# A change to a kernel

A Trainium2 kernel in raw Bass. Each change is traced through the code before it is run; then its result is given, and at the end why.

## The inputs

The reference program's inputs, by name, type and shape:

~~~text
x: float32 [8, 512, 1024]
cond_2048: float32 [8, 1024]
L0_cond_Wq: float32 [16, 512, 32]
L0_cond_Wk: float32 [16, 512, 32]
L0_cond_Wv: float32 [16, 512, 32]
L0_cond_Wo: float32 [512, 512]
L1_cond_coupling: float32 [1024, 1024]
L1_cond_bias: float32 [1024]
~~~

## The kernel

This version passes the check below.

~~~python
import concourse.bass as bass
from concourse import mybir
from contextlib import ExitStack
F32 = mybir.dt.float32
F16 = mybir.dt.float16
I32 = mybir.dt.int32
ALU = mybir.AluOpType
ACT = mybir.ActivationFunctionType
AX = mybir.AxisListType
P = 128
B = 8
T = 512
N = 1024
NC = N // P
KT = T // P
DK = 32
VROW = 2 * DK
COLS = NC * B
BANK = 512
NBANK = 8
HALVES = N // BANK
TILES = BANK // P
MASKED = -1e30
DT, EPS, ALPHA, BETA, CLAMP = 0.01, 0.08, 0.7, 0.8, 20.0
SHIFT = ALPHA / BETA
STAGES = 4
STEPS = T
RISE = DT / 2 * EPS
STEP = [DT / 2, DT / 2, DT, DT / 6]
THIRD = 5592405 / 2 ** 24
G1 = [1 - BETA * RISE, 1.0, 0.0]
G2 = [1 - BETA * RISE * G1[0], -BETA * RISE * G1[1], 1.0]
G3 = [1 - 2 * BETA * RISE * G2[0], -2 * BETA * RISE * G2[1], -2 * BETA * RISE * G2[2]]
P_SUM = [(k == 0) + 2 * G1[k] + 2 * G2[k] + G3[k] for k in range(3)]
Q_SUM = [-DT * RISE * G2[0], 1 - DT * RISE * G2[1], 2 - DT * RISE * G2[2]]
CHUNKS = [(0, 1), (1, 3), (3, 6), (6, 8)]
NCH = len(CHUNKS)
ORDER = [(0, 2), (0, 0), (0, 1), (1, 2), (1, 3), (1, 0), (1, 1), (2, 0), (2, 1), (3, 0), (3, 1), (3, 2),
         (2, 2), (0, 3), (3, 3), (2, 3)]
PARTS = 2
MOVING = 32
PE_STAGES = 2
UNROLLED = 2
TANH_SCALE = 4096.0
COUP_EXP = 14
DRIVE_LOADS = 8
MATRICES = 4
FILLED = MATRICES + 8
STORE_STEPS = 32
def build(nc, x, x_pt, cond, cond_p, wq, wk, wv, wo, coupling_t, bias_p, out_pt):
    ctx = ExitStack()
    with ctx:
        def sb(name, shape, dt=F32):
            return ctx.enter_context(nc.sbuf_tensor(name, shape, dt))
        def sem(name):
            return ctx.enter_context(nc.semaphore(name))
        drive = sb("drive", [P, T + 2, COLS])
        steps = drive[:, 1:1 + T, :]
        drive_cols = drive[:, :, :].rearrange("p t c -> p (t c)")
        coup = sb("coup", [P, NC, PARTS, N], F16)
        tanh_parts = sb("tanh_parts", [P, 2, NC, MOVING], F16)
        xb = sb("xb", [P, KT, N])
        w_qkv = sb("w_qkv", [P, KT, 3 * DK])
        q_aug = sb("q_aug", [P, N])
        k_aug = sb("k_aug", [P, N])
        head_t = sb("head_t", [P, BANK])
        wo_sum = sb("wo_sum", [P, T])
        mask_v = sb("mask_v", [P, N])
        mask_bc = mask_v[0:DK + 1, :]
        v_t = mask_v[VROW:VROW + DK, :]
        v_sb = sb("v_sb", [P, NC, DK])
        probs = sb("probs", [P, 2, N])
        probs_t = sb("probs_t", [P, NC, BANK])
        neg_max = sb("neg_max", [P, NC])
        row_sum = sb("row_sum", [P, NC])
        inv_sum = sb("inv_sum", [P, NC])
        row_scale = sb("row_scale", [P, NC])
        ident = sb("ident", [P, P])
        stack = sb("stack", [P, P // DK, DK])
        stack_sum = sb("stack_sum", [P, DK])
        ones_row = sb("ones_row", [1, P])
        col_max = sb("col_max", [P, NC])
        all_max = sb("all_max", [P, 1])
        top = sb("top", [1, 1])
        power = sb("power", [P, 1])
        inv_power = sb("inv_power", [P, 1])
        coup_scale = sb("coup_scale", [P, 1])
        cond_sb = sb("cond_sb", [P, NC, B])
        bias_sb = sb("bias_sb", [P, NC])
        step_scale = sb("step_scale", [P, STAGES])
        states = iter(range(0, KT * N, COLS))
        def state():
            first = next(states)
            return xb[:, :, :].rearrange("p c n -> p (c n)")[:, first:first + COLS]
        q_st = [state() for s in range(STAGES)]
        q_raw = state()
        half_sum = state()
        tanh_sb = state()
        square = state()
        square0 = state()
        cubic = state()
        base = state()
        z = state()
        z2 = state()
        z3 = state()
        p_st = state()
        p_raw = state()
        bias_b = state()
        drive_b = state()
        drive_p = state()
        g0 = state()
        y = state()
        y_less = state()
        q_share = state()
        rise = [state() for k in (1, 2)]
        q_sum = [state() for k in range(3)]
        p_sum = [state() for k in range(4)]
        z_rest = state()
        ps = ctx.enter_context(nc.psum_tensor("ps", [P, NBANK, BANK], F32))
        score_ps = [ps[:, 0:2, :].rearrange("p a n -> p (a n)"), ps[:, 2:4, :].rearrange("p a n -> p (a n)")]
        turn_ps = [ps[:, 4, :], ps[:, 5, :]]
        head_ps = ps[:, 6, :]
        out_ps = [ps[:, 7, :], ps[:, 6, :]]
        qkv_ps = score_ps[0]
        small_ps = ps[:, 7, :]
        coup_loaded = [sem(f"coup_loaded{c}") for c in range(NC)]
        consts_loaded = sem("consts_loaded")
        wo_loaded = sem("wo_loaded")
        drive_loaded = sem("drive_loaded")
        x_loaded = sem("x_loaded")
        mask_loaded = sem("mask_loaded")
        stored = sem("stored")
        pool_ready = sem("pool_ready")
        stack_ready = sem("stack_ready")
        wo_summed = sem("wo_summed")
        wo_ready = sem("wo_ready")
        maxes_ready = sem("maxes_ready")
        max_turned = sem("max_turned")
        top_ready = sem("top_ready")
        max_spread = sem("max_spread")
        scale_ready = sem("scale_ready")
        coup_high = sem("coup_high")
        coup_low = sem("coup_low")
        setup = sem("setup")
        qkv_done = sem("qkv_done")
        q_ready = sem("q_ready")
        k_ready = sem("k_ready")
        v_copied = sem("v_copied")
        mask_row_ready = sem("mask_row_ready")
        v_turned = sem("v_turned")
        v_ready = sem("v_ready")
        scores_done = sem("scores_done")
        max_ready = sem("max_ready")
        probs_ready = sem("probs_ready")
        turned = [sem("turned0"), sem("turned1")]
        turned_copied = [sem("turned_copied0"), sem("turned_copied1")]
        head_done = sem("head_done")
        head_ready = sem("head_ready")
        inv_ready = sem("inv_ready")
        row_scale_ready = sem("row_scale_ready")
        out_done = sem("out_done")
        out_added = sem("out_added")
        product_done = [sem(f"product_done{j}") for j in range(NCH)]
        half_ready = [sem(f"half_ready{j}") for j in range(NCH)]
        q_next = [sem(f"q_next{j}") for j in range(NCH)]
        tanh_ready = [sem(f"tanh_ready{j}") for j in range(NCH)]
        high_ready = [sem(f"high_ready{j}") for j in range(NCH)]
        parts_ready = [sem(f"parts_ready{j}") for j in range(NCH)]
        square_ready = sem("square_ready")
        cubic_ready = sem("cubic_ready")
        base_ready = sem("base_ready")
        p_ready = sem("p_ready")
        q_share_ready = sem("q_share_ready")
        clipped = sem("clipped")
        square0_ready = sem("square0_ready")
        traced = sem("traced")
        drive_p_ready = sem("drive_p_ready")
        def cols(t, blocks):
            return t[:, B * blocks[0]:B * blocks[1]]
        def by_block(t, blocks):
            return cols(t, blocks).rearrange("p (c b) -> p c b", b=B)
        def product(stage, j, part):
            w = CHUNKS[j][1] - CHUNKS[j][0]
            return ps[:, NCH * (stage % 2) + j, 0:w * MOVING].rearrange(
                "p (c m) -> p c m", m=MOVING)[:, :, B * part:B * (part + 1)]
        def tanh_part(parity, j, part):
            return tanh_parts[:, parity, CHUNKS[j][0]:CHUNKS[j][1], B * part:B * (part + 1)]
        def coup_stage(c):
            first = T - (NC - c) * N // COLS
            return steps[:, first:first + N // COLS, :].rearrange("p t c -> p (t c)")
        def wait_if_any(engine, semaphore, count):
            if not (isinstance(count, int) and count == 0):
                engine.wait_ge(semaphore, count)
        block = ctx.enter_context(nc.Block())
        @block.sync
        def _(sp):
            for i, w in enumerate((wq, wk, wv)):
                sp.dma_start(w_qkv[:, :, DK * i:DK * (i + 1)],
                             w.rearrange("(c p) d -> p c d", p=P)).then_inc(consts_loaded, 16)
            sp.dma_start(cond_sb[:, :, :], cond_p).then_inc(consts_loaded, 16)
            sp.dma_start(bias_sb[:, :], bias_p).then_inc(consts_loaded, 16)
            def load(b):
                wait_if_any(sp, qkv_done, b)
                sp.dma_start(xb[:, :, :], x[bass.ds(b, 1), :, :].rearrange("o (c p) n -> p (o c) n", p=P))\
                  .then_inc(x_loaded, 16)
                wait_if_any(sp, k_ready, b)
                wait_if_any(sp, mask_row_ready, b)
                sp.dma_start(mask_bc[:, :], cond[bass.ds(b, 1), :].broadcast_to([DK + 1, N]))\
                  .then_inc(mask_loaded, 16)
            load(0)
            for c in range(NC):
                sp.dma_start(coup_stage(c), coupling_t[P * c:P * (c + 1), :]).then_inc(coup_loaded[c], 16)
            for i in range(DRIVE_LOADS):
                if i == DRIVE_LOADS - DRIVE_LOADS // 4:
                    sp.wait_ge(coup_high, NC)
                    sp.wait_ge(coup_low, NC)
                s = slice(i * T // DRIVE_LOADS, (i + 1) * T // DRIVE_LOADS)
                sp.dma_start(steps[:, s, :], x_pt[:, s, :]).then_inc(drive_loaded, 16)
            with sp.Fori(1, B) as b:
                load(b)
            with sp.Fori(0, T // STORE_STEPS) as i:
                sp.wait_ge(traced, i * STORE_STEPS + (1 + STORE_STEPS))
                sp.dma_start(out_pt[:, bass.ds(i * STORE_STEPS, STORE_STEPS), :],
                             steps[:, bass.ds(i * STORE_STEPS, STORE_STEPS), :]).then_inc(stored, 16)
            sp.wait_ge(stored, 16 * (T // STORE_STEPS))
        @block.gpsimd
        def _(pool):
            nc.gpsimd.memset(ident[:, :], 0.0).then_inc(pool_ready, 1)
            pool.wait_ge(pool_ready, 1)
            nc.gpsimd.memset(stack[:, :, :], 0.0).then_inc(pool_ready, 1)
            pool.wait_ge(pool_ready, 2)
            nc.gpsimd.affine_select(out=ident[:, :], in_=ident[:, :], compare_op=ALU.not_equal, fill=1.0,
                                    base=0, pattern=[[-1, P]], channel_multiplier=1).then_inc(pool_ready, 1)
            pool.wait_ge(pool_ready, 3)
            nc.gpsimd.affine_select(out=stack[:, :, :], in_=stack[:, :, :], compare_op=ALU.not_equal,
                                    fill=1.0, base=0, pattern=[[-DK, P // DK], [-1, DK]],
                                    channel_multiplier=1).then_inc(pool_ready, 1)
            fills = [(wo_sum[:, :], 0.0), (ones_row[:, :], 1.0), (head_t[:, :], 0.0),
                     (q_aug[:, :], 0.0), (k_aug[:, :], 0.0), (q_aug[DK:DK + 1, :], 1.0),
                     (drive[:, 0, :], 0.0), (drive[:, 1 + T, :], 0.0)]
            for i, (buffer, value) in enumerate(fills):
                pool.wait_ge(pool_ready, 4 + i)
                nc.gpsimd.memset(buffer, value).then_inc(pool_ready, 1)
        @block.scalar
        def _(act):
            act.dma_start(probs[:, :, :].rearrange("p a (c n) -> p (a c) n", n=T),
                          wo.rearrange("(c p) n -> p c n", p=P)).then_inc(wo_loaded, 16)
            def copy_turned(b, t):
                act.wait_ge(turned[1], b * NC + (t + 1))
                q0 = P * (t % TILES)
                if t % TILES == 0:
                    wait_if_any(act, head_done, b * HALVES + t // TILES)
                nc.scalar.activation(probs_t[:, 4:8, q0:q0 + P],
                                     turn_ps[1].rearrange("p (k q) -> p k q", q=P), ACT.Copy)\
                  .then_inc(turned_copied[1], 1)
            def copy_q_v(b):
                act.wait_ge(qkv_done, b + 1)
                nc.scalar.activation(q_aug[0:DK, :], qkv_ps[0:DK, :], ACT.Copy).then_inc(q_ready, 1)
                nc.scalar.activation(v_t[:, :], qkv_ps[2 * DK:3 * DK, :], ACT.Copy).then_inc(v_copied, 1)
            def copy_head(b, half):
                act.wait_ge(head_done, b * HALVES + (half + 1))
                wait_if_any(act, out_done, b * NC + TILES * half)
                nc.scalar.activation(head_t[0:DK, :], head_ps[0:DK, :], ACT.Copy).then_inc(head_ready, 1)
            def attend(b, more):
                for t in range(NC):
                    act.wait_ge(max_ready, b * NC + (t + 1))
                    if t < 2:
                        wait_if_any(act, turned[1], b * NC)
                    else:
                        act.wait_ge(turned[1], b * NC + (t - 1))
                    nc.scalar.activation(probs[:, t % 2, :], score_ps[t % 2], ACT.Exp,
                                         bias=neg_max[:, t:t + 1],
                                         accum_out=row_sum[:, t:t + 1]).then_inc(probs_ready, 1)
                    if t == TILES + 1:
                        copy_head(b, 0)
                    if t >= 1:
                        copy_turned(b, t - 1)
                if more:
                    copy_q_v(b + 1)
                copy_turned(b, NC - 1)
                copy_head(b, 1)
            act.wait_ge(pool_ready, FILLED)
            copy_q_v(0)
            act.wait_ge(scale_ready, 1)
            for c in range(NC):
                nc.scalar.activation(coup[:, c, 0, :], coup_stage(c), ACT.Copy,
                                     scale=coup_scale[:, 0:1]).then_inc(coup_high, 1)
            attend(0, True)
            with act.Fori(1, B - 1) as b:
                attend(b, True)
            attend(B - 1, False)
            def tanh(q, j, count):
                act.wait_ge(q_next[j], count)
                nc.scalar.activation(cols(tanh_sb, CHUNKS[j]), cols(q, CHUNKS[j]), ACT.Tanh)\
                  .then_inc(tanh_ready[j], 1)
            def split_high(parity, j, count):
                act.wait_ge(tanh_ready[j], count)
                nc.scalar.activation(tanh_part(parity, j, 0), by_block(tanh_sb, CHUNKS[j]), ACT.Copy,
                                     scale=TANH_SCALE).then_inc(high_ready[j], 1)
            for j in range(NCH):
                tanh(q_st[0], j, 1)
                split_high(0, j, 1)
            with act.Fori(1, 1 + STAGES * STEPS, STAGES * UNROLLED) as now:
                for u in range(STAGES * UNROLLED):
                    s, parity = u % STAGES, (u + 1) % 2
                    made = act.snap(now + 1)
                    q = q_st[s + 1] if s + 1 < STAGES else q_raw
                    tanh(q, 0, made)
                    tanh(q, 1, made)
                    split_high(parity, 0, made)
                    split_high(parity, 1, made)
                    tanh(q, 2, made)
                    split_high(parity, 2, made)
                    tanh(q, 3, made)
                    if s + 1 < STAGES:
                        nc.scalar.activation(square[:, :], q_st[s + 1][:, :], ACT.Square)\
                          .then_inc(square_ready, 2 if s == 0 else 1)
                    split_high(parity, 3, made)
                    if s == 0:
                        nc.scalar.activation(q_share[:, :], q_st[0][:, :], ACT.Copy, scale=1 - THIRD)\
                          .then_inc(q_share_ready, STAGES)
                    now = made
        @block.tensor
        def _(pe):
            pe.wait_ge(stack_ready, 1)
            pe.wait_ge(wo_loaded, 16)
            wo_rows = probs[:, :, :].rearrange("p a (c n) -> p (a c) n", n=T)
            for c in range(KT):
                last = nc.tensor.matmul(head_ps[0:DK, :], stack_sum[:, :], wo_rows[:, c, :],
                                        start=(c == 0), stop=(c == KT - 1))
            last.then_inc(wo_summed, 1)
            def scores(b, t):
                if t == 1:
                    wait_if_any(pe, probs_ready, b * NC)
                if t >= 2:
                    pe.wait_ge(probs_ready, b * NC + (t - 1))
                for h in range(HALVES):
                    last = nc.tensor.matmul(score_ps[t % 2][:, BANK * h:BANK * (h + 1)],
                                            q_aug[:, P * t:P * (t + 1)], k_aug[:, BANK * h:BANK * (h + 1)],
                                            start=True, stop=True)
                last.then_inc(scores_done, 1)
            def turn(b, t):
                pe.wait_ge(probs_ready, b * NC + (t + 1))
                for h in range(2):
                    if t == 0 and h == 0:
                        pe.wait_ge(v_ready, b + 1)
                    elif t == 0:
                        wait_if_any(pe, turned_copied[h], b * NC)
                    else:
                        pe.wait_ge(turned_copied[h], b * NC + t)
                    for k in range(4):
                        kb = 4 * h + k
                        last = nc.tensor.transpose(turn_ps[h][:, P * k:P * (k + 1)],
                                                   probs[:, t % 2, P * kb:P * (kb + 1)], ident[:, :])
                    last.then_inc(turned[h], 1)
            def head(b, half):
                for h in range(2):
                    pe.wait_ge(turned_copied[h], b * NC + TILES * (half + 1))
                if half == 0:
                    wait_if_any(pe, out_added, b * NC)
                else:
                    pe.wait_ge(out_added, b * NC + TILES)
                for k in range(NC):
                    last = nc.tensor.matmul(head_ps[0:DK, :], v_sb[:, k, :], probs_t[:, k, :],
                                            start=(k == 0), stop=(k == NC - 1))
                last.then_inc(head_done, 1)
            def output(b, t):
                pe.wait_ge(head_ready, b * HALVES + (t // TILES + 1))
                if t % TILES >= 2:
                    pe.wait_ge(out_added, b * NC + (t - 1))
                q0 = P * (t % TILES)
                nc.tensor.matmul(out_ps[t % 2], head_t[:, q0:q0 + P], wo_sum[:, :], start=True, stop=True)\
                  .then_inc(out_done, 1)
            def project(b):
                pe.wait_ge(x_loaded, b * 16 + 16)
                if not isinstance(b, int) or b > 0:
                    pe.wait_ge(probs_ready, b * NC - 1)
                for h in range(HALVES):
                    for c in range(KT):
                        last = nc.tensor.matmul(qkv_ps[0:3 * DK, BANK * h:BANK * (h + 1)], w_qkv[:, c, :],
                                                xb[:, c, BANK * h:BANK * (h + 1)],
                                                start=(c == 0), stop=(c == KT - 1))
                last.then_inc(qkv_done, 1)
            def attend(b, more):
                pe.wait_ge(v_copied, b + 1)
                wait_if_any(pe, turned_copied[0], b * NC)
                pe.wait_ge(q_ready, b + 1)
                pe.wait_ge(k_ready, b + 1)
                pe.wait_ge(mask_row_ready, b + 1)
                scores(b, 0)
                for c in range(NC):
                    last = nc.tensor.transpose(turn_ps[0][:, DK * c:DK * (c + 1)],
                                               v_t[:, P * c:P * (c + 1)],
                                               ident[VROW:VROW + DK, VROW:VROW + DK])
                last.then_inc(v_turned, 1)
                for t in range(1, NC):
                    scores(b, t)
                    if t == TILES + 1:
                        head(b, 0)
                    turn(b, t - 1)
                    if t > TILES + 1:
                        output(b, t - TILES - 2)
                if more:
                    project(b + 1)
                turn(b, NC - 1)
                for t in range(2, TILES):
                    output(b, t)
                head(b, 1)
                for t in range(TILES, NC):
                    output(b, t)
            pe.wait_ge(consts_loaded, 16 * 5)
            project(0)
            pe.wait_ge(maxes_ready, 2)
            pe.wait_ge(pool_ready, FILLED)
            nc.tensor.transpose(small_ps[0:1, 0:P], all_max[:, :], ident[:, :]).then_inc(max_turned, 1)
            pe.wait_ge(top_ready, 1)
            nc.tensor.matmul(small_ps[:, 0:1], ones_row[:, :], top[:, :], start=True, stop=True)\
              .then_inc(max_spread, 1)
            pe.wait_ge(wo_ready, 1)
            attend(0, True)
            with pe.Fori(1, B - 1) as b:
                attend(b, True)
            attend(B - 1, False)
            with pe.Fori(1, 1 + STAGES * STEPS, PE_STAGES) as now:
                for s in range(PE_STAGES):
                    begun = [False] * NCH
                    seen = [False] * NCH
                    left = [NCH] * NCH
                    for place, (kj, j) in enumerate(ORDER):
                        if not seen[kj]:
                            pe.wait_ge(parts_ready[kj], now)
                            seen[kj] = True
                        left[j] -= 1
                        n0, n1 = CHUNKS[j]
                        for n in range(n0, n1):
                            col = MOVING * (n - n0)
                            for k in range(*CHUNKS[kj]):
                                for part in range(PARTS):
                                    last = nc.tensor.matmul(
                                        ps[:, NCH * (s % 2) + j, col:col + MOVING],
                                        coup[:, k, part, P * n:P * (n + 1)],
                                        tanh_parts[:, s % 2, k, :],
                                        start=not begun[j],
                                        stop=(left[j] == 0 and k == CHUNKS[kj][1] - 1 and part == PARTS - 1),
                                        skip_group_check=True)
                                    begun[j] = True
                        if left[j] == 0:
                            last.then_inc(product_done[j], 1)
                        if place == len(ORDER) // 2:
                            after = pe.snap(now + 1)
                    now = after
        @block.vector
        def _(dve):
            V = nc.vector
            def axpy(out, a, factor, c, op1=ALU.add):
                return V.scalar_tensor_tensor(out=out, in0=a, scalar=factor, in1=c, op0=ALU.mult, op1=op1)
            dve.wait_ge(pool_ready, MATRICES)
            V.tensor_reduce(stack_sum[:, :], stack[:, :, :].rearrange("p i d -> p d i"), AX.X, ALU.add)\
             .then_inc(stack_ready, 1)
            dve.wait_ge(wo_summed, 1)
            dve.wait_ge(pool_ready, MATRICES + 1)
            V.tensor_copy(wo_sum[0:DK, :], head_ps[0:DK, :]).then_inc(wo_ready, 1)
            def row_max(b, t):
                dve.wait_ge(scores_done, b * NC + (t + 1))
                V.tensor_reduce(neg_max[:, t:t + 1], score_ps[t % 2], AX.X, ALU.max, negate=True)\
                 .then_inc(max_ready, 1)
            def copy_turned_low(b, t):
                dve.wait_ge(turned[0], b * NC + (t + 1))
                q0 = P * (t % TILES)
                if t % TILES == 0:
                    wait_if_any(dve, head_done, b * HALVES + t // TILES)
                V.tensor_copy(probs_t[:, 0:4, q0:q0 + P], turn_ps[0].rearrange("p (k q) -> p k q", q=P))\
                 .then_inc(turned_copied[0], 1)
            def scale_rows(b, half):
                r = slice(TILES * half, TILES * (half + 1))
                dve.wait_ge(probs_ready, b * NC + TILES * (half + 1))
                V.reciprocal(inv_sum[:, r], row_sum[:, r]).then_inc(inv_ready, 1)
                dve.wait_ge(inv_ready, b * HALVES + (half + 1))
                V.tensor_tensor(row_scale[:, r].rearrange("p (c o) -> p c o", o=1),
                                inv_sum[:, r].rearrange("p (c o) -> p c o", o=1),
                                cond_sb[:, r, bass.ds(b, 1)], ALU.mult).then_inc(row_scale_ready, 1)
            def add_output(b, t):
                dve.wait_ge(out_done, b * NC + (t + 1))
                dve.wait_ge(row_scale_ready, b * HALVES + (t // TILES + 1))
                column = steps[:, :, bass.ds(b + B * t, 1)].rearrange("p t o -> p (t o)")
                axpy(column, out_ps[t % 2], row_scale[:, t:t + 1], column).then_inc(out_added, 1)
            dve.wait_ge(consts_loaded, 16 * 5)
            dve.wait_ge(pool_ready, FILLED)
            def scale_k(b):
                dve.wait_ge(qkv_done, b + 1)
                dve.wait_ge(mask_loaded, b * 16 + 16)
                axpy(k_aug[0:DK, :], qkv_ps[DK:2 * DK, :], DK ** -0.5, mask_bc[0:DK, :], ALU.mult)\
                    .then_inc(k_ready, 1)
                V.tensor_scalar(k_aug[DK:DK + 1, :], mask_bc[DK:DK + 1, :], -MASKED, MASKED, ALU.mult, ALU.add)\
                 .then_inc(mask_row_ready, 1)
            def attend(b, more):
                dve.wait_ge(v_turned, b + 1)
                V.tensor_copy(v_sb[:, :, :].rearrange("p c d -> p (c d)"), turn_ps[0][:, 0:NC * DK])\
                 .then_inc(v_ready, 1)
                for t in range(NC):
                    row_max(b, t)
                    if t >= 1:
                        copy_turned_low(b, t - 1)
                    if t == TILES + 1:
                        scale_rows(b, 0)
                    if t > TILES + 1:
                        if isinstance(b, int) and b == 0:
                            dve.wait_ge(drive_loaded, 16 * DRIVE_LOADS)
                        add_output(b, t - TILES - 2)
                if more:
                    scale_k(b + 1)
                copy_turned_low(b, NC - 1)
                for t in range(2, TILES):
                    add_output(b, t)
                scale_rows(b, 1)
                for t in range(TILES, NC):
                    add_output(b, t)
            for c in range(NC):
                dve.wait_ge(coup_loaded[c], 16)
                last = V.tensor_reduce(col_max[:, c:c + 1], coup_stage(c), AX.X, ALU.max,
                                       apply_absolute_value=True)
            last.then_inc(maxes_ready, 1)
            dve.wait_ge(maxes_ready, 1)
            V.tensor_reduce(all_max[:, :], col_max[:, :], AX.X, ALU.max).then_inc(maxes_ready, 1)
            scale_k(0)
            dve.wait_ge(max_turned, 1)
            V.tensor_reduce(top[:, :], small_ps[0:1, 0:P], AX.X, ALU.max).then_inc(top_ready, 1)
            dve.wait_ge(max_spread, 1)
            V.tensor_scalar(all_max[:, :], small_ps[:, 0:1], 2.0 ** -100, 2.0 ** 100, ALU.max, ALU.min)\
             .then_inc(setup, 1)
            dve.wait_ge(setup, 1)
            V.tensor_scalar(power[:, :].bitcast(I32), all_max[:, :].bitcast(I32), 0x7f800000, None,
                            ALU.bitwise_and).then_inc(setup, 1)
            dve.wait_ge(setup, 2)
            V.reciprocal(inv_power[:, :], power[:, :]).then_inc(setup, 1)
            dve.wait_ge(setup, 3)
            V.tensor_scalar(coup_scale[:, :], inv_power[:, :], 2.0 ** COUP_EXP, None, ALU.mult)\
             .then_inc(scale_ready, 1)
            for s in range(STAGES):
                last = V.tensor_scalar(step_scale[:, s:s + 1], power[:, :], 2.0 ** -COUP_EXP,
                                       STEP[s] / TANH_SCALE, ALU.mult, ALU.mult)
            last.then_inc(setup, 1)
            dve.wait_ge(scale_ready, 1)
            for c in range(NC):
                dve.wait_ge(coup_high, c + 1)
                V.scalar_tensor_tensor(out=coup[:, c, 1, :], in0=coup_stage(c), scalar=coup_scale[:, 0:1],
                                       in1=coup[:, c, 0, :], op0=ALU.mult, op1=ALU.subtract)\
                 .then_inc(coup_low, 1)
            attend(0, True)
            with dve.Fori(1, B - 1) as b:
                attend(b, True)
            attend(B - 1, False)
            V.memset(tanh_parts[:, :, :, :], 0.0)
            V.tensor_copy(q_st[0][:, :], cond_sb[:, :, :].rearrange("p c b -> p (c b)"))
            V.tensor_scalar(p_st[:, :], cond_sb[:, :, :].rearrange("p c b -> p (c b)"), -SHIFT, None, ALU.add)
            V.memset(z[:, :], 0.0).then_inc(setup, 1)
            dve.wait_ge(setup, 5)
            for c in range(NC):
                last = V.tensor_scalar(cols(bias_b, (c, c + 1)), cols(z, (c, c + 1)), bias_sb[:, c:c + 1],
                                       -SHIFT, ALU.add, ALU.add)
            last.then_inc(setup, 1)
            dve.wait_ge(setup, 6)
            for j in range(NCH):
                V.engine_nop().then_inc(q_next[j], 1)
            V.tensor_tensor(drive_b[:, :], steps[:, 0, :], bias_b[:, :], ALU.add).then_inc(setup, 1)
            dve.wait_ge(setup, 7)
            V.tensor_tensor(drive_p[:, :], drive_b[:, :], p_st[:, :], ALU.subtract)\
             .then_inc(drive_p_ready, 1)
            def add_high(s, j, now):
                if j == 0:
                    dve.wait_ge(base_ready, now)
                dve.wait_ge(product_done[j], now)
                axpy(by_block(half_sum, CHUNKS[j]), product(s, j, 0), step_scale[:, s:s + 1],
                     by_block(base, CHUNKS[j])).then_inc(half_ready[j], 1)
            def add_low(s, j, now):
                dve.wait_ge(half_ready[j], now)
                out = q_st[s + 1] if s + 1 < STAGES else q_raw
                axpy(by_block(out, CHUNKS[j]), product(s, j, 1), step_scale[:, s:s + 1],
                     by_block(half_sum, CHUNKS[j])).then_inc(q_next[j], 1)
            def split_low(parity, j, made):
                dve.wait_ge(high_ready[j], made)
                axpy(tanh_part(parity, j, 1), by_block(tanh_sb, CHUNKS[j]), TANH_SCALE,
                     tanh_part(parity, j, 0), ALU.subtract).then_inc(parts_ready[j], 1)
            def cubic_of(stage, count):
                dve.wait_ge(square_ready if stage else square0_ready, count)
                V.scalar_tensor_tensor(out=cubic[:, :], in0=(square if stage else square0)[:, :], scalar=-3.0,
                                       in1=q_st[stage][:, :], op0=ALU.add, op1=ALU.mult)\
                 .then_inc(cubic_ready, 1)
            def base_of(stage, made):
                dve.wait_ge(cubic_ready, made)
                axpy(base[:, :], cubic[:, :], -STEP[stage] / 3, [z, z2, z3, z][stage][:, :])\
                    .then_inc(base_ready, 1)
            def z_of_first():
                axpy(z[:, :], drive_p[:, :], DT / 2, q_st[0][:, :])
            def z_of_second():
                axpy(z2[:, :], g0[:, :], -DT / 2 * RISE, z[:, :])
            def y_of():
                axpy(y[:, :], drive_p[:, :], DT, q_st[0][:, :])
            def y_less_g0():
                axpy(y_less[:, :], g0[:, :], -DT * RISE * G1[0], y[:, :])
            def z_of_third():
                axpy(z3[:, :], rise[0][:, :], -DT * RISE * G1[1], y_less[:, :])
            def rise_of(stage):
                V.tensor_tensor(rise[stage - 1][:, :], q_st[stage][:, :], q_st[0][:, :], ALU.subtract)
            def q_sum_g0():
                axpy(q_sum[0][:, :], g0[:, :], Q_SUM[0] / (DT / 2), drive_p[:, :])
            def q_sum_r1():
                axpy(q_sum[1][:, :], q_sum[0][:, :], DT / 2 / Q_SUM[1], rise[0][:, :])
            def q_sum_r2():
                axpy(q_sum[2][:, :], rise[1][:, :], Q_SUM[2] / Q_SUM[1], q_sum[1][:, :])
            def z_without_last(now):
                dve.wait_ge(q_share_ready, now)
                axpy(z_rest[:, :], q_sum[2][:, :], THIRD * Q_SUM[1], q_share[:, :])
            def z_of_last(made):
                dve.wait_ge(q_next[NCH - 1], made)
                axpy(z[:, :], q_st[3][:, :], THIRD, z_rest[:, :])
            def g0_of():
                axpy(g0[:, :], p_st[:, :], -BETA, q_st[0][:, :])
            def p_sum_g0():
                axpy(p_sum[0][:, :], g0[:, :], P_SUM[0], q_st[0][:, :], ALU.subtract)
            def p_sum_r(k):
                axpy(p_sum[k][:, :], rise[k - 1][:, :], P_SUM[k], p_sum[k - 1][:, :])
            def p_sum_q3():
                V.tensor_tensor(p_sum[3][:, :], p_sum[2][:, :], q_st[3][:, :], ALU.add)
            def p_next():
                axpy(p_raw[:, :], p_sum[3][:, :], DT / 6 * EPS, p_st[:, :])
            def clip_p():
                V.tensor_scalar(p_st[:, :], p_raw[:, :], -CLAMP - SHIFT, CLAMP - SHIFT, ALU.max, ALU.min)\
                 .then_inc(p_ready, STAGES)
            def look_ahead(at):
                V.tensor_tensor(drive_b[:, :], drive_cols[:, bass.ds(at, COLS)], bias_b[:, :], ALU.add)
            def drive_less_p(now):
                dve.wait_ge(p_ready, now)
                V.tensor_tensor(drive_p[:, :], drive_b[:, :], p_st[:, :], ALU.subtract)
            def clip_q(made):
                dve.wait_ge(q_next[NCH - 1], made)
                V.tensor_scalar(q_st[0][:, :], q_raw[:, :], -CLAMP, CLAMP, ALU.max, ALU.min)\
                 .then_inc(clipped, 1)
            def square_of_clipped(steps_done):
                dve.wait_ge(clipped, steps_done)
                V.tensor_tensor(square0[:, :], q_st[0][:, :], q_st[0][:, :], ALU.mult)\
                 .then_inc(square0_ready, 1)
            def trace(at):
                at = drive_cols[:, bass.ds(at, COLS)]
                V.tensor_tensor(at, at, q_st[0][:, :], ALU.add).then_inc(traced, 1)
            dve.wait_ge(drive_p_ready, 1)
            z_of_first()
            V.tensor_tensor(square0[:, :], q_st[0][:, :], q_st[0][:, :], ALU.mult).then_inc(setup, 1)
            for j in range(NCH):
                split_low(0, j, 1)
            dve.wait_ge(setup, 8)
            V.scalar_tensor_tensor(out=cubic[:, :], in0=square0[:, :], scalar=-3.0, in1=q_st[0][:, :],
                                   op0=ALU.add, op1=ALU.mult).then_inc(cubic_ready, 1)
            base_of(0, 1)
            def stage(s, now):
                parity = (s + 1) % 2
                if s == 2:
                    rise_of(2)
                if s == 3:
                    p_sum_q3()
                add_high(s, 0, now)
                add_high(s, 1, now)
                add_low(s, 0, now)
                add_low(s, 1, now)
                if s == 0:
                    g0_of()
                    y_of()
                if s == 1:
                    rise_of(1)
                    p_sum_g0()
                if s == 2:
                    q_sum_r2()
                    p_sum_r(2)
                if s == 3:
                    p_next()
                    look_ahead((now + STAGES) * (COLS // STAGES))
                made = after(now)
                add_high(s, 2, now)
                split_low(parity, 0, made)
                split_low(parity, 1, made)
                add_low(s, 2, now)
                add_high(s, 3, now)
                if s == 0:
                    z_of_second()
                if s == 1:
                    z_of_third()
                if s == 2:
                    z_without_last(now)
                if s == 3:
                    clip_p()
                    steps_done = steps_until(now)
                add_low(s, 3, now)
                if s == 0:
                    y_less_g0()
                if s == 1:
                    q_sum_r1()
                if s == 2:
                    trace((now - 3) * (COLS // STAGES))
                if s == 3:
                    drive_less_p(now)
                    clip_q(made)
                split_low(parity, 2, made)
                if s == 0:
                    q_sum_g0()
                if s == 1:
                    p_sum_r(1)
                if s == 2:
                    z_of_last(made)
                if s == 3:
                    square_of_clipped(steps_done)
                    z_of_first()
                    split_low(parity, 3, made)
                    cubic_of(0, steps_done)
                else:
                    cubic_of(s + 1, made)
                    split_low(parity, 3, made)
                base_of((s + 1) % STAGES, made)
                return made
            def after(now):
                return now + 1 if isinstance(now, int) else dve.snap(now + 1)
            def steps_until(now):
                return now // STAGES if isinstance(now, int) else dve.snap(now >> 2)
            order = [(s + 1) % STAGES for s in range(STAGES)] * UNROLLED
            stage(0, 1)
            with dve.Fori(2, 2 + STAGES * (STEPS - UNROLLED), STAGES * UNROLLED) as now:
                for s in order:
                    now = stage(s, now)
            now = 2 + STAGES * (STEPS - UNROLLED)
            for s in order[:-1]:
                now = stage(s, now)
            trace(STEPS * COLS)
def kernel(x, cond_2048, L0_cond_Wq, L0_cond_Wk, L0_cond_Wv, L0_cond_Wo, L1_cond_coupling, L1_cond_bias):
    import numpy as np
    import concourse.bacc as bacc
    from concourse.bass_utils import run_bass_kernel_spmd
    x, cond, coupling, bias = (np.asarray(a) for a in (x, cond_2048, L1_cond_coupling, L1_cond_bias))
    arrays = {
        "x": x,
        "x_pt": x.reshape(B, T, NC, P).transpose(3, 1, 2, 0).reshape(P, T, COLS),
        "cond": cond,
        "cond_p": cond.reshape(B, NC, P).transpose(2, 1, 0),
        "wq": np.asarray(L0_cond_Wq)[1],
        "wk": np.asarray(L0_cond_Wk)[1],
        "wv": np.asarray(L0_cond_Wv)[1],
        "wo": np.asarray(L0_cond_Wo),
        "coupling_t": coupling.T,
        "bias_p": bias.reshape(NC, P).T,
    }
    arrays = {k: np.ascontiguousarray(a) for k, a in arrays.items()}
    nc = bacc.Bacc("TRN2", target_bir_lowering=False, num_devices=1,
                   dynamic_dma_scratch_size=1024)
    args = [nc.dram_tensor(f"in_{k}", a.shape, mybir.dt.from_np(a.dtype), kind="ExternalInput").ap()
            for k, a in arrays.items()]
    out = nc.dram_tensor("out_pt", (P, T, COLS), F32, kind="ExternalOutput").ap()
    build(nc, *args, out)
    r = run_bass_kernel_spmd(nc, [{f"in_{k}": a for k, a in arrays.items()}], core_ids=[0])
    got = np.asarray(r.results[0]["out_pt"])
    return np.ascontiguousarray(got.reshape(P, T, NC, B).transpose(3, 1, 2, 0).reshape(B, T, N))
~~~

## The check

Each version is built for the chip and then run in the instruction-level simulator with its race detector on. The run must end, and the outputs must be finite and agree with the reference within bounds. A version can fail by a data race, a semaphore race, a deadlock, NaN or inf, wrong values, a read of memory that it has not written, or a refusal by the build. The simulator fills memory that was never written with NaN and refuses most reads of bytes that still belong to an earlier tile.

## Change 1, to the kernel above

~~~diff
--- before.py
+++ after.py
@@ -33,12 +33,13 @@
 G3 = [1 - 2 * BETA * RISE * G2[0], -2 * BETA * RISE * G2[1], -2 * BETA * RISE * G2[2]]
 P_SUM = [(k == 0) + 2 * G1[k] + 2 * G2[k] + G3[k] for k in range(3)]
 Q_SUM = [-DT * RISE * G2[0], 1 - DT * RISE * G2[1], 2 - DT * RISE * G2[2]]
-CHUNKS = [(0, 1), (1, 3), (3, 6), (6, 8)]
+CHUNKS = [(0, 3), (3, 8)]
 NCH = len(CHUNKS)
-ORDER = [(0, 2), (0, 0), (0, 1), (1, 2), (1, 3), (1, 0), (1, 1), (2, 0), (2, 1), (3, 0), (3, 1), (3, 2),
-         (2, 2), (0, 3), (3, 3), (2, 3)]
+ORDER = [(0, 0), (0, 1), (1, 0), (1, 1)]
 PARTS = 2
-MOVING = 32
+SQ = 32
+STRIPS = P // SQ
+ROWS = PARTS * B
 PE_STAGES = 2
 UNROLLED = 2
 TANH_SCALE = 4096.0
@@ -57,8 +58,9 @@
         drive = sb("drive", [P, T + 2, COLS])
         steps = drive[:, 1:1 + T, :]
         drive_cols = drive[:, :, :].rearrange("p t c -> p (t c)")
-        coup = sb("coup", [P, NC, PARTS, N], F16)
-        tanh_parts = sb("tanh_parts", [P, 2, NC, MOVING], F16)
+        coup = sb("coup", [P, NC, PARTS, STRIPS, NC, SQ], F16)
+        tanh_parts = sb("tanh_parts", [P, 2, NC, ROWS], F16)
+        turned_sums = sb("turned_sums", [P, NC, SQ])
         xb = sb("xb", [P, KT, N])
         w_qkv = sb("w_qkv", [P, KT, 3 * DK])
         q_aug = sb("q_aug", [P, N])
@@ -161,6 +163,7 @@
         out_done = sem("out_done")
         out_added = sem("out_added")
         product_done = [sem(f"product_done{j}") for j in range(NCH)]
+        product_turned = [sem(f"product_turned{j}") for j in range(NCH)]
         half_ready = [sem(f"half_ready{j}") for j in range(NCH)]
         q_next = [sem(f"q_next{j}") for j in range(NCH)]
         tanh_ready = [sem(f"tanh_ready{j}") for j in range(NCH)]
@@ -179,15 +182,18 @@
             return t[:, B * blocks[0]:B * blocks[1]]
         def by_block(t, blocks):
             return cols(t, blocks).rearrange("p (c b) -> p c b", b=B)
-        def product(stage, j, part):
+        def product(stage, j):
             w = CHUNKS[j][1] - CHUNKS[j][0]
-            return ps[:, NCH * (stage % 2) + j, 0:w * MOVING].rearrange(
-                "p (c m) -> p c m", m=MOVING)[:, :, B * part:B * (part + 1)]
+            return ps[:, NCH * (stage % 2) + j, 0:w * SQ]
+        def turned_sum(j, part):
+            return turned_sums[:, CHUNKS[j][0]:CHUNKS[j][1], B * part:B * (part + 1)]
         def tanh_part(parity, j, part):
             return tanh_parts[:, parity, CHUNKS[j][0]:CHUNKS[j][1], B * part:B * (part + 1)]
         def coup_stage(c):
             first = T - (NC - c) * N // COLS
             return steps[:, first:first + N // COLS, :].rearrange("p t c -> p (t c)")
+        def coup_strip(c, g):
+            return coup_stage(c).rearrange("p (c g i) -> p g c i", g=STRIPS, i=SQ)[:, g, :, :]
         def wait_if_any(engine, semaphore, count):
             if not (isinstance(count, int) and count == 0):
                 engine.wait_ge(semaphore, count)
@@ -283,8 +289,10 @@
             copy_q_v(0)
             act.wait_ge(scale_ready, 1)
             for c in range(NC):
-                nc.scalar.activation(coup[:, c, 0, :], coup_stage(c), ACT.Copy,
-                                     scale=coup_scale[:, 0:1]).then_inc(coup_high, 1)
+                for g in range(STRIPS):
+                    last = nc.scalar.activation(coup[:, c, 0, g, :, :], coup_strip(c, g), ACT.Copy,
+                                                scale=coup_scale[:, 0:1])
+                last.then_inc(coup_high, 1)
             attend(0, True)
             with act.Fori(1, B - 1) as b:
                 attend(b, True)
@@ -305,17 +313,12 @@
                     s, parity = u % STAGES, (u + 1) % 2
                     made = act.snap(now + 1)
                     q = q_st[s + 1] if s + 1 < STAGES else q_raw
-                    tanh(q, 0, made)
-                    tanh(q, 1, made)
-                    split_high(parity, 0, made)
-                    split_high(parity, 1, made)
-                    tanh(q, 2, made)
-                    split_high(parity, 2, made)
-                    tanh(q, 3, made)
+                    for j in range(NCH):
+                        tanh(q, j, made)
+                        split_high(parity, j, made)
                     if s + 1 < STAGES:
                         nc.scalar.activation(square[:, :], q_st[s + 1][:, :], ACT.Square)\
                           .then_inc(square_ready, 2 if s == 0 else 1)
-                    split_high(parity, 3, made)
                     if s == 0:
                         nc.scalar.activation(q_share[:, :], q_st[0][:, :], ACT.Copy, scale=1 - THIRD)\
                           .then_inc(q_share_ready, STAGES)
@@ -432,18 +435,17 @@
                             seen[kj] = True
                         left[j] -= 1
                         n0, n1 = CHUNKS[j]
-                        for n in range(n0, n1):
-                            col = MOVING * (n - n0)
-                            for k in range(*CHUNKS[kj]):
-                                for part in range(PARTS):
+                        for k in range(*CHUNKS[kj]):
+                            for part in range(PARTS):
+                                for g in range(STRIPS):
                                     last = nc.tensor.matmul(
-                                        ps[:, NCH * (s % 2) + j, col:col + MOVING],
-                                        coup[:, k, part, P * n:P * (n + 1)],
+                                        product(s, j)[SQ * g:SQ * g + ROWS, :],
                                         tanh_parts[:, s % 2, k, :],
+                                        coup[:, k, part, g, n0:n1, :].rearrange("p c i -> p (c i)"),
                                         start=not begun[j],
                                         stop=(left[j] == 0 and k == CHUNKS[kj][1] - 1 and part == PARTS - 1),
-                                        skip_group_check=True)
-                                    begun[j] = True
+                                        tile_position=(0, SQ * g), skip_group_check=True)
+                                begun[j] = True
                         if left[j] == 0:
                             last.then_inc(product_done[j], 1)
                         if place == len(ORDER) // 2:
@@ -543,14 +545,16 @@
             dve.wait_ge(scale_ready, 1)
             for c in range(NC):
                 dve.wait_ge(coup_high, c + 1)
-                V.scalar_tensor_tensor(out=coup[:, c, 1, :], in0=coup_stage(c), scalar=coup_scale[:, 0:1],
-                                       in1=coup[:, c, 0, :], op0=ALU.mult, op1=ALU.subtract)\
-                 .then_inc(coup_low, 1)
+                for g in range(STRIPS):
+                    last = V.scalar_tensor_tensor(out=coup[:, c, 1, g, :, :], in0=coup_strip(c, g),
+                                                  scalar=coup_scale[:, 0:1], in1=coup[:, c, 0, g, :, :],
+                                                  op0=ALU.mult, op1=ALU.subtract)
+                last.then_inc(coup_low, 1)
             attend(0, True)
             with dve.Fori(1, B - 1) as b:
                 attend(b, True)
             attend(B - 1, False)
-            V.memset(tanh_parts[:, :, :, :], 0.0)
+            V.memset(ps[:, 0:2 * NCH, :].rearrange("p a n -> p (a n)"), 0.0)
             V.tensor_copy(q_st[0][:, :], cond_sb[:, :, :].rearrange("p c b -> p (c b)"))
             V.tensor_scalar(p_st[:, :], cond_sb[:, :, :].rearrange("p c b -> p (c b)"), -SHIFT, None, ALU.add)
             V.memset(z[:, :], 0.0).then_inc(setup, 1)
@@ -566,16 +570,20 @@
             dve.wait_ge(setup, 7)
             V.tensor_tensor(drive_p[:, :], drive_b[:, :], p_st[:, :], ALU.subtract)\
              .then_inc(drive_p_ready, 1)
+            def turn_product(s, j, now):
+                dve.wait_ge(product_done[j], now)
+                V.transpose(turned_sums[:, CHUNKS[j][0]:CHUNKS[j][1], :].rearrange("p c r -> p (c r)"),
+                            product(s, j)).then_inc(product_turned[j], 1)
             def add_high(s, j, now):
                 if j == 0:
                     dve.wait_ge(base_ready, now)
-                dve.wait_ge(product_done[j], now)
-                axpy(by_block(half_sum, CHUNKS[j]), product(s, j, 0), step_scale[:, s:s + 1],
+                dve.wait_ge(product_turned[j], now)
+                axpy(by_block(half_sum, CHUNKS[j]), turned_sum(j, 0), step_scale[:, s:s + 1],
                      by_block(base, CHUNKS[j])).then_inc(half_ready[j], 1)
             def add_low(s, j, now):
                 dve.wait_ge(half_ready[j], now)
                 out = q_st[s + 1] if s + 1 < STAGES else q_raw
-                axpy(by_block(out, CHUNKS[j]), product(s, j, 1), step_scale[:, s:s + 1],
+                axpy(by_block(out, CHUNKS[j]), turned_sum(j, 1), step_scale[:, s:s + 1],
                      by_block(half_sum, CHUNKS[j])).then_inc(q_next[j], 1)
             def split_low(parity, j, made):
                 dve.wait_ge(high_ready[j], made)
@@ -654,52 +662,50 @@
             base_of(0, 1)
             def stage(s, now):
                 parity = (s + 1) % 2
+                made = after(now)
                 if s == 2:
                     rise_of(2)
                 if s == 3:
                     p_sum_q3()
+                turn_product(s, 0, now)
+                if s == 3:
+                    p_next()
                 add_high(s, 0, now)
-                add_high(s, 1, now)
                 add_low(s, 0, now)
-                add_low(s, 1, now)
                 if s == 0:
                     g0_of()
+                if s == 1:
+                    rise_of(1)
+                if s == 2:
+                    q_sum_r2()
+                if s == 3:
+                    look_ahead((now + STAGES) * (COLS // STAGES))
+                turn_product(s, 1, now)
+                if s == 0:
                     y_of()
                 if s == 1:
-                    rise_of(1)
                     p_sum_g0()
                 if s == 2:
-                    q_sum_r2()
                     p_sum_r(2)
-                if s == 3:
-                    p_next()
-                    look_ahead((now + STAGES) * (COLS // STAGES))
-                made = after(now)
-                add_high(s, 2, now)
-                split_low(parity, 0, made)
-                split_low(parity, 1, made)
-                add_low(s, 2, now)
-                add_high(s, 3, now)
-                if s == 0:
-                    z_of_second()
-                if s == 1:
-                    z_of_third()
-                if s == 2:
-                    z_without_last(now)
                 if s == 3:
                     clip_p()
                     steps_done = steps_until(now)
-                add_low(s, 3, now)
+                add_high(s, 1, now)
+                split_low(parity, 0, made)
+                add_low(s, 1, now)
                 if s == 0:
+                    z_of_second()
                     y_less_g0()
                 if s == 1:
+                    z_of_third()
                     q_sum_r1()
                 if s == 2:
+                    z_without_last(now)
                     trace((now - 3) * (COLS // STAGES))
                 if s == 3:
                     drive_less_p(now)
                     clip_q(made)
-                split_low(parity, 2, made)
+                split_low(parity, 1, made)
                 if s == 0:
                     q_sum_g0()
                 if s == 1:
@@ -709,11 +715,9 @@
                 if s == 3:
                     square_of_clipped(steps_done)
                     z_of_first()
-                    split_low(parity, 3, made)
                     cubic_of(0, steps_done)
                 else:
                     cubic_of(s + 1, made)
-                    split_low(parity, 3, made)
                 base_of((s + 1) % STAGES, made)
                 return made
             def after(now):
~~~

### Trace

1. The hunks in order.
- Constants: `CHUNKS` becomes (0,3),(3,8), so `NCH` = 2. `ORDER` becomes four pairs. `MOVING` goes; `SQ` = 32, `STRIPS` = 4 and `ROWS` = 16 arrive.
- Buffers: `coup` is [P,8,2,4,8,32] F16, `tanh_parts` shrinks to 16 columns, `turned_sums` [P,8,32] F32 is new.
- Semaphores: `product_turned[j]` is new.
- Helpers: `product(stage, j)` is a bank slice of w*32 columns; `turned_sum` and `coup_strip` are new.
- ACT: four activations per `coup` block; the tanh and split order becomes a plain loop over j.
- PE: operands swapped, four column tiles, banks 0 to 3.
- DVE: four low-part operations per block; a memset of `ps` banks 0 to 3 replaces that of `tanh_parts`; `turn_product`; the stage body is reordered.

2. SBUF space, in bytes per partition. `drive` 131584, `coup` 32768, `tanh_parts` 512, `turned_sums` 1024: 165888. `xb` 16384, `w_qkv` 1536, `q_aug` and `k_aug` 8192, `head_t` and `wo_sum` 4096, `mask_v` 4096: 200192. `v_sb` 1024, `probs` 8192, `probs_t` 16384: 225792. Four row statistics 128, `ident` 512, `stack` 512, `stack_sum` 128, `ones_row` 512, `col_max` 32: 227616. Five scalars 20, `cond_sb` 256, `bias_sb` 32, `step_scale` 16: 227940.
The limit is 229376, less 1024 if the scratch argument counts per partition: about 228,200. That leaves about 250. With 32-byte rounding the total is about 228096, which still fits. Coarser rounding might not fit, and the printed code does not settle it. A small risk stays.

3. Layout of `coup`. `"p (c g i) -> p g c i"` sends column 128c+32g+i to strip g, block c, lane i. The write `coup[:, c, 0, g, :, :]` has shape [128,8,32], as does `coup_strip(c, g)`. The low part uses the same indices. `last.then_inc(coup_high, 1)` marks the fourth strip, and the wait `coup_high, c + 1` follows it. The reload of `drive` waits for both counts at 8. This closes.

4. Matmul. The stationary operand is `tanh_parts[:, s % 2, k, :]`, [128,16]; the moving one is [128, 96] or [128, 160], contiguous in (c i). The output is partitions 32g to 32g+15 of one bank, with `tile_position=(0, SQ * g)`. The Trainium skill on TensorE says the column position must match the output's start partition at 0/32/64/96; it does. K = 128 for every tile, so there is no clash of row tiles.
Does `start` of strip 1 clear strip 0's bits? The PSUM page gives the zero region as the bank times the written quadrants, so each strip clears only its own. `begun[j] = True` comes after the strip loop, so all four strips get `start` once. Accumulation is right.

5. Transpose. The 32×32 blocks give out[32g+i, 32c+m] = in[32g+m, 32c+i], with m = 8*part+b. `turned_sum(j, part)` takes columns 8*part to 8*part+8. The values are right. Rows 16 to 31 of each quadrant are read too; the memset of banks 0 to 3 wrote them, and matmuls leave inactive partitions' data untouched. The input is PSUM and the output SBUF, both F32. This closes.

6. Is the memset ordered after the last attention users of banks 0 to 3? The last Exp raises `probs_ready`, `turn(b, 7)` waits on it, then copies, `head_done`, `head_ready`, `out_done`, and the last `add_output` waits on that. PE's first main-loop write waits `parts_ready[0]`, raised by DVE after `dve.wait_ge(setup, 5)`. Ordered.

7. PE and DVE progress. In stage now = 1: pairs (0,0), (0,1) after `parts_ready[0]`; (1,0), (1,1) after `parts_ready[1]`. `product_done[0]` fires at place 2, `product_done[1]` at place 3, and `after` is set at place 2. DVE turns bank 0 while PE writes bank 1. Stage 2 uses banks 2 and 3; stage 3 returns to bank 0 only after `split_low` of stage 2, behind the turns of stage 1. ACT needs `q_next[0]`, then raises `high_ready[0]`, which `split_low(parity, 0, made)` needs after `add_low(s, 0, now)`. `square_ready` follows `q_next[1]`. No cycle, through the last stage as well.

8. Same-engine dependences on DVE. The Trainium skill on VectorE says that the drain does not make a same-engine read after write safe, and that a semaphore or one intervening operation removed the stale read in its measurement. The old body puts a covering wait between each producer and consumer. The new order has to be tested pair by pair.
- s = 0: `g0_of`, `y_of`, then `add_high(s, 1)` raises `half_ready[1]`, which `add_low(s, 1)` waits for; `z_of_second` and `y_less_g0` follow. Covered.
- s = 1: `rise_of(1)` and `p_sum_g0` precede the same wait. Covered.
- s = 2: `rise_of(2)` precedes `turn_product(s, 0)`, whose `product_turned[0]` is waited for before `q_sum_r2`. Covered.

9. s = 3: `p_sum_q3()` writes `p_sum[3]`; then `turn_product(s, 0, now)`; then `p_next()` reads `p_sum[3]`. The only wait between them is `dve.wait_ge(product_done[j], now)`, raised by PE. PE's stage rests on `parts_ready` from the stage before, issued ahead of `p_sum_q3`. No semaphore therefore says that `p_sum[3]` has landed. Formerly `add_low(s, 0, now)` with its `half_ready[0]` wait stood between. Only one operation intervenes now. On hardware that was enough in the measurement, but it is not a declared order.

10. s = 2: `z_without_last(now)` writes `z_rest` after `add_low(s, 1, now)`. Then come `trace` and `split_low(parity, 1, made)`, and `z_of_last(made)` reads `z_rest`. Its wait is `q_next[NCH - 1]`, now `q_next[1]`, raised by the `add_low` before `z_without_last`. The `high_ready[1]` wait also derives from that older increment. Formerly `z_without_last` stood before `add_low(s, 3, now)`, so the `q_next[3]` wait covered it. This edge is lost as well. It occurs first at now = 3, earlier than step 9's pair at now = 4.

11. Remaining pairs. `p_raw`: `p_next` precedes `add_high(s, 0)`, and the `half_ready[0]` wait covers it before `clip_p`. `drive_b` and `p_st`: `p_ready` covers both. `q_st[0]`: `clipped` covers it. `z`: `cubic_ready` covers it before `base_of`. `half_sum` and `turned_sums` have their own waits.

12. Forecast. Values, banks and progress hold; space is tight but appears to fit. Two reads, `z_rest` in `z_of_last` and `p_sum[3]` in `p_next`, lost the DVE wait that ordered them behind their writes. With a detector that takes order from semaphores only, the first is met in stage 2 of the first step on every schedule, as a data race. A pass remains possible if the detector accepts in-order execution with operations between.

Verdict before the run: it fails with a data race (chance of passing: 27 in 100).

### Result

The version failed with a data race.

~~~text
RaceCondition: Single-core race (core 0)
READ(xb) without proper synchronization with prior op WRITE(xb) which is DVE instruction #363, but this READ is only synchronized with DVE instructions through #362.
Prior Instruction I-1826 : DVE TensorScalarPtr wait:S[q_share_ready]>=R[DVE_tmp_1790] out=[dt.float32@xb_set+2048:[[4096, 128], [1, 64]]] in=[dt.float32@xb_set+1728:[[4096, 128], [1, 64]], 0.3333333138917851, dt.float32@xb_set+1408:[[4096, 128], [1, 64]]] op0=AluOpType.mult reverse0=False op1=AluOpType.add reverse1=False apply_transpose=False is_tensor_scalar_addr=False is_scalar_tensor_tensor=True is_tensor_tensor_scan=False negate_second_output=False 
Current Instruction I-1839 : DVE TensorScalarPtr wait:S[q_next1]>=R[DVE_tmp_1819] out=[dt.float32@xb_set+704:[[4096, 128], [1, 64]]] in=[dt.float32@xb_set+192:[[4096, 128], [1, 64]], 0.3333333134651184, dt.float32@xb_set+2048:[[4096, 128], [1, 64]]] op0=AluOpType.mult reverse0=False op1=AluOpType.add reverse1=False apply_transpose=False is_tensor_scalar_addr=False is_scalar_tensor_tensor=True is_tensor_tensor_scan=False negate_second_output=False 
~~~

## Trying a fix

Step 10 found it: I-1826 is `z_without_last`, DVE write #363, and I-1839 is `z_of_last`, whose `q_next1` wait reaches only #362, `add_low(s, 1, now)`. The write belongs before that increment. Step 9's `p_sum[3]` pair has the same slip and needs its write before `cubic_of(3, made)`.

~~~diff
--- before.py
+++ after.py
@@ -666,6 +666,4 @@
                 if s == 2:
                     rise_of(2)
-                if s == 3:
-                    p_sum_q3()
                 turn_product(s, 0, now)
                 if s == 3:
@@ -693,4 +691,6 @@
                 add_high(s, 1, now)
                 split_low(parity, 0, made)
+                if s == 2:
+                    z_without_last(now)
                 add_low(s, 1, now)
                 if s == 0:
@@ -701,5 +701,4 @@
                     q_sum_r1()
                 if s == 2:
-                    z_without_last(now)
                     trace((now - 3) * (COLS // STAGES))
                 if s == 3:
@@ -713,4 +712,5 @@
                 if s == 2:
                     z_of_last(made)
+                    p_sum_q3()
                 if s == 3:
                     square_of_clipped(steps_done)
~~~

The `q_next[1]` wait now covers `z_rest`, whose input `q_sum[2]` is covered by `product_turned[1]`. `p_sum_q3` runs after the `q_next[1]` wait that covers `q_st[3]`, and the `cubic_ready` wait in `base_of` covers `p_sum[3]` before `p_next`. Counts, space and arithmetic stay the same, and `q_share_ready` needs only stage 0 of ACT. The remaining risk is a fault later than stage 2 that the first message hid. Chance of passing: 90 in 100.

The patched version passed the check.

The run confirms that the patched version passes the check; it was not run on a chip. The patch cures the fault: the wait on `q_next[1]` now covers `z_rest`. The `p_sum[3]` hunks were not tested alone. The cause's "needs its write before `cubic_of(3, made)`" is too narrow: with `p_sum_q3()` left in place, `p_next()` after `add_high(s, 0, now)` would have its read of `p_sum[3]` covered by the `product_turned[0]` wait. `clip_p()` would then have to follow `add_high(s, 1, now)`, since the `half_ready[0]` wait would no longer cover `p_raw`.

## Why change 1 failed

The deciding rule, that a DVE read needs synchronization reaching at least its DVE writer, comes from the message. The first kernel met it by issuing `z_without_last` before `add_low(s, 3, now)`. The Trainium skill's VectorE page agrees that the drain is no fence, but measured that one intervening DVE operation removes the stale read. Here `trace` and `split_low` intervene, so likely only the checker objects; not run on a chip.

The trace in hindsight. The forecast was right. Step 10 decided it: it named the `z_rest` pair, the older `q_next[1]` increment and stage `s == 2` at now = 3.

Step 2's fit rested on a guess about scratch and rounding; the simulator run settles that the failing version builds.

Step 9's second pair, `p_sum[3]` from `p_sum_q3` to `p_next`, is not named by the message. By the same rule it is likely a race in the failing version; no run showed it. The patched version does not have it: `p_sum_q3()` now follows `z_of_last(made)` in stage `s == 2`, and the `cubic_ready` wait in `base_of` is met by a DVE instruction after it.

To carry over. When vector instructions are reordered or chunks merged, check for each same-engine write and later read that there is an explicit drain between them, or that some wait between them is met by the write's own increment, by that of a later vector instruction, or by another engine's increment that is ordered after one of these. A wait met by an older increment does not cover the write.
